# A change to a kernel

A Trainium2 kernel in Tile. Each change is traced through the code before it is run; then its result is given, and at the end why.

## The inputs

From the reference program:

~~~python
kernel_name = 'mk_adj_resnorm_d4_adj_128_b6d986'
~~~

The reference program's inputs, by name, type and shape:

~~~text
x: float32 [16, 1024, 128]
adj: float32 [16, 1024, 1024]
nodemask: bool [16, 1024]
L0_gnn_Wv: float32 [128, 128]
L0_gnn_bv: float32 [128]
L0_gnn_Wk: float32 [128, 128]
L0_gnn_bk: float32 [128]
L0_gnn_Wq: float32 [128, 128]
L0_gnn_bq: float32 [128]
L1_gnn_W: float32 [256, 128]
L1_gnn_b: float32 [128]
L2_gnn_W1: float32 [128, 256]
L2_gnn_b1: float32 [256]
L2_gnn_W2: float32 [256, 128]
L2_gnn_b2: float32 [128]
L2_gnn_eps: float32 [1]
L3_gnn_Wr1: float32 [128, 128]
L3_gnn_Wx1: float32 [128, 128]
L3_gnn_b1: float32 [128]
L3_gnn_g1: float32 [128]
L3_gnn_be1: float32 [128]
L3_gnn_Wr2: float32 [128, 128]
L3_gnn_Wx2: float32 [128, 128]
L3_gnn_b2: float32 [128]
L3_gnn_g2: float32 [128]
L3_gnn_be2: float32 [128]
L3_gnn_Wr3: float32 [128, 128]
L3_gnn_Wx3: float32 [128, 128]
L3_gnn_b3: float32 [128]
L3_gnn_g3: float32 [128]
L3_gnn_be3: float32 [128]
L3_gnn_Wl: float32 [384, 128]
L3_gnn_bl: float32 [128]
~~~

## The kernel

This version passes the check below. Parts that the changes do not touch are left out, as marked.

~~~python
from contextlib import ExitStack
import numpy as np
import concourse.bass as bass
from concourse import mybir
from concourse._compat import with_exitstack
from concourse.masks import make_identity
F32 = mybir.dt.float32
F32R = mybir.dt.float32r
BF = mybir.dt.bfloat16
F8 = mybir.dt.float8e4
U8 = mybir.dt.uint8
AF = mybir.ActivationFunctionType
ALU = mybir.AluOpType
PSUM = bass.MemoryType.PSUM
DRAM = bass.MemoryType.DRAM
B, N, D, H2 = 16, 1024, 128, 256
P = 128
T = N // P
GS = 7
# ... lines 20 to 26 stand in the diff
LOWEST = -(2.0**100)
MAGIC = 2.0**23
CLAMP_HI = 90000000000000.0
PENALTY = 2.0**100
LN_EPS = 1e-5
def subset_tables():
    s = np.arange(P)
    lit = np.zeros((CH, GC, P), np.float32)
    for j in range(CH):
        lit[j, j // GS] = np.where((s >> (j % GS)) & 1, 1.0, -1.0)
    size = sum((s >> k) & 1 for k in range(GS))
    return lit, (1.0 - size).astype(np.float32).reshape(P, 1)
@with_exitstack
def tile_graph_layers(ctx: ExitStack, tc, a, out):
    nc = tc.nc
    x, adj, adjT = a["x"], a["adj"], a["adjT"]
    halves = (slice(0, 512), slice(512, 1024))
# ... lines 44 to 54 stand in the diff
    make_identity(nc, ident_b)
    penalty = consts.tile([P, P], BF, name="penalty")
    nc.vector.tensor_scalar_mul(penalty, ident, PENALTY)
    ones = consts.tile([P, P], F32, name="ones")
    nc.vector.memset(ones, 1.0)
    ones_b = consts.tile([P, P], BF, name="ones_b")
    nc.vector.memset(ones_b, 1.0)
    mhalf = consts.tile([P, T], F32, name="mhalf")
    nc.vector.memset(mhalf, -0.5)
    lit = consts.tile([CH, GC, P], F8, name="lit")
    nc.gpsimd.dma_start(out=lit, in_=a["lit"])
    one_less = consts.tile([P, 1], F32, name="one_less")
    nc.sync.dma_start(out=one_less, in_=a["one_less"])
    def weight(name, shape=(P, P), how=None, pool=consts):
        t = pool.tile(list(shape), F32, name="w_" + name)
        src = a[name] if how is None else a[name].rearrange(how[0], **how[1])
        nc.scalar.dma_start(out=t, in_=src)
        return t
    def column(name, n=1, pool=consts):
        return weight(name, (P, n), ("(c p) -> p c", {"p": P}), pool)
    def row(name, pool=consts):
        return weight(name, (1, P), ("(o f) -> o f", {"o": 1}), pool)
    WqT, WkT, WvT = (weight(f"L0_gnn_W{c}T") for c in "qkv")
    bq, bk, bv = column("L0_gnn_bq"), column("L0_gnn_bk"), row("L0_gnn_bv")
    W01 = weight("L1_gnn_W", (P, 2, P), ("(c p) o -> p c o", {"p": P}))
    b01 = column("L1_gnn_b")
    Wd = consts.tile([P, P], F32, name="Wd")
    nc.vector.tensor_sub(Wd, W01[:, 0, :], W01[:, 1, :])
    W1, b1 = weight("L2_gnn_W1", (P, H2)), column("L2_gnn_b1", 2)
    W2 = weight("L2_gnn_W2", (P, 2, P), ("(c p) o -> p c o", {"p": P}))
    b2 = row("L2_gnn_b2")
# ... lines 86 to 91 stand in the diff
    pm = bank("pm")
    for t in range(T):
        nc.tensor.transpose(pm[:, t * B:(t + 1) * B], half_mask[:, t * P:(t + 1) * P], ident[:B, :B])
    nc.vector.tensor_copy(nm.rearrange("p t b -> p (t b)"), pm[:, :T * B])
    nc.vector.tensor_scalar(half_mask, half_mask, 0.5, None, op0=ALU.mult)
    half_rows = consts.tile([P, K, Q], F32, name="half_rows")
    for b in range(B):
        q, g = divmod(b, G)
        nc.gpsimd.dma_start(out=half_rows[g * R:(g + 1) * R, :, q],
                            in_=a["nodemask"][b].rearrange("(k r) -> r k", r=R))
    nc.vector.tensor_scalar(half_rows, half_rows, 0.5, None, op0=ALU.mult)
    of_graph = consts.tile([P, G], F32, name="of_graph")
    nc.vector.tensor_reduce(of_graph, ident.rearrange("p (g r) -> p g r", g=G), axis=mybir.AxisListType.X, op=ALU.add)
    above = consts.tile([P, Q, R], BF, name="above")
    nc.vector.memset(above, 1.0)
    running = consts.tile([P, Q, R], BF, name="running")
    nc.vector.memset(running, 1.0)
    nc.vector.memset(running[:, :, 0:1], 0.0)
    for g in range(G):
        nc.gpsimd.affine_select(out=above[g * R:(g + 1) * R], in_=above[g * R:(g + 1) * R], pattern=[[0, Q], [1, R]],
# ... lines 112 to 117 stand in the diff
    removed_T = dram.tile([K, P, Q, N], BF, name="removed_T")
    def transposed(dst, src):
        for h in range(2):
            p = bank("ptr")
# ... lines 122 to 136 stand in the diff
        gp.tensor_add(mean, st[:, :, 1], st[:, :, 4])
        gp.tensor_sub(apart, st[:, :, 1], st[:, :, 4])
        gp.tensor_scalar(mean, mean, -0.5, 0.0, op0=ALU.mult, op1=ALU.add)
        gp.tensor_mul(apart, apart, apart)
        gp.tensor_add(var, st[:, :, 2], st[:, :, 5])
        gp.tensor_scalar(var, var, 1.0 / D, LN_EPS, op0=ALU.mult, op1=ALU.add)
        gp.tensor_scalar(apart, apart, 0.25, 0.0, op0=ALU.mult, op1=ALU.add)
        gp.tensor_add(var, var, apart)
        gp.tensor_tensor(rs, var, mhalf, op=ALU.pow)
        gp.tensor_mul(mean, mean, rs)
# ... lines 147 to 314 stand in the diff
            hit = dil.tile([B, R, R], BF, name="hit")
            nc.gpsimd.memset(hit, 0.0)
            def load(k):
                own = slice(k * R, (k + 1) * R)
                E = dil.tile([P, Q, N], U8, name="E", bufs=2)
                for g in range(G):
                    nc.gpsimd.dma_start(out=E[g * R:(g + 1) * R], in_=adj_q[g, own])
                gone_T = None
                if k > 1:
                    gone_T = dil.tile([P, Q, N], BF, name="gone_T")
                    for q in range(Q):
                        nc.sync.dma_start(out=gone_T[:, q, :(k - 1) * R],
                                          in_=removed_T[k, :, q, :(k - 1) * R])
                counts = dil.tile([P, 5, Q], F32, name="counts", bufs=2)
                nc.gpsimd.memset(counts, 0.0)
                V = dil.tile([B, R, R], BF, name="V", bufs=2)
                return E, V, gone_T, counts
            def prepare(k, E, V, gone_T, counts):
                own = slice(k * R, (k + 1) * R)
                square = dil.tile([P, Q, R], BF, name="square")
                nc.vector.tensor_copy(square, E[:, :, own])
                square_T = dil.tile([P, Q, R], BF, name="square_T")
                nc.vector.transpose(square_T.rearrange("p q m -> p (q m)"), square.rearrange("p q m -> p (q m)"))
                upper = dil.tile([P, Q, R], BF, name="upper")
                nc.vector.tensor_mul(upper, square, above)
                nc.vector.tensor_reduce(counts[:, 3, :], square, axis=axis, op=ALU.add)
                yield
                U = dil.tile([P, Q, R], BF, name="U")
                nc.vector.tensor_tensor_scan(U.rearrange("p q m -> p (q m)"), running.rearrange("p q m -> p (q m)"),
                                             upper.rearrange("p q m -> p (q m)"), 0.0, op0=ALU.mult, op1=ALU.add)
# ... lines 345 to 347 left out
                far = dil.tile([P, Q, R], F32, name="far")
                nc.vector.scalar_tensor_tensor(far, U, FAR, upper, op0=ALU.add, op1=ALU.mult)
                Vp = dil.tile([P, Q, R], BF, name="Vp")
                nc.vector.tensor_scalar(Vp, far, -1.0, FAR, op0=ALU.mult, op1=ALU.add)
                Vd = dram.tile([B, R, R], BF, name=f"above{k}")
                for g in range(G):
                    nc.sync.dma_start(out=Vd.rearrange("(q g) n m -> g n q m", g=G)[g], in_=Vp[g * R:(g + 1) * R])
                nc.sync.dma_start(out=V, in_=Vd)
                yield
                for q in range(Q):
                    if k > 1:
                        nc.vector.scalar_tensor_tensor(
                            E[:, q, :(k - 1) * R], E[:, q, :(k - 1) * R], 1.0, gone_T[:, q, :(k - 1) * R],
                            op0=ALU.mult, op1=ALU.is_gt, accum_out=counts[:, 0, q:q + 1])
                    if k < K - 1:
                        junk = dil.tile([P, N], U8, name="junk")
                        nc.scalar.activation(junk[:, :N - (k + 1) * R], E[:, q, (k + 1) * R:], AF.Copy,
                                             accum_out=counts[:, 1, q:q + 1])
                    yield
            now, last_T = load(0), None
            for _ in prepare(0, *now):
                pass
            for k in range(K):
                E, V, _, counts = now
                own = slice(k * R, (k + 1) * R)
                if k:
                    prev = slice((k - 1) * R, k * R)
                    nc.vector.tensor_tensor(E[:, :, prev], E[:, :, prev], last_T[:, :, 0, :], op=ALU.is_gt)
                    nc.vector.tensor_reduce(counts[:, 2, :], E[:, :, prev], axis=axis, op=ALU.add)
# ... lines 377 to 388 stand in the diff
                nc.vector.scalar_tensor_tensor(rest, p[:B, R:2 * R], 0.5, half_mask[:, own], op0=ALU.add, op1=ALU.mult)
# ... lines 390 to 396 stand in the diff
                        next(ahead, None)
                    m = slice(k * R + n, k * R + n + 1)
                    mine = low[:, n:n + 1]
                    sc = small.tile([B, 6], F32, name="sc")
                    half, sf, none, at, to = (sc[:, i:i + 1] for i in range(5))
                    gp.tensor_scalar(half, mine, half_mask[:, m], rest[:, n:n + 1], op0=ALU.mult, op1=ALU.add)
                    gp.tensor_scalar(sf, half, MAGIC, -MAGIC, op0=ALU.add, op1=ALU.add)
                    gp.tensor_scalar(sf, half, 5.5, sf, op0=ALU.is_gt, op1=ALU.mult)
                    gp.tensor_scalar(none, half, 1.0, FAR, op0=ALU.is_le, op1=ALU.mult)
                    gp.tensor_sub(at, mine, sf)
                    gp.tensor_scalar(to, at, sf, none, op0=ALU.subtract, op1=ALU.subtract)
                    last = small.tile([B, R], F32, name="last_rank")
                    gp.tensor_scalar(hit[:, n, n + 1:], V[:, n, n + 1:], at, None, op0=ALU.is_equal)
# ... lines 410 to 430 stand in the diff
                nc.vector.tensor_scalar(sf, half, MAGIC, -MAGIC, op0=ALU.add, op1=ALU.add)
                scale = dil.tile([P, Q], F32, name="scale")
                nc.vector.tensor_scalar(scale, half, 5.5, None, op0=ALU.is_gt)
                nc.vector.tensor_mul(sf, sf, scale)
                centre = dil.tile([P, Q], F32, name="centre")
                nc.vector.tensor_scalar_mul(centre, sf, -1.5)
                width = dil.tile([P, Q], F32, name="width")
                nc.vector.tensor_scalar(width, half, 1.0, -1.0, op0=ALU.is_gt, op1=ALU.add)
                nc.vector.scalar_tensor_tensor(width, sf, 0.5, width, op0=ALU.mult, op1=ALU.add)
# ... lines 440 to 452 stand in the diff
                                                       op0=ALU.is_equal, op1=ALU.mult)
                        nc.sync.dma_start(out=removed[k, :, q - 1, :], in_=gone)
                        if after:
                            nc.vector.transpose(last_T[:, q - 1].rearrange("p k r -> p (k r)"),
                                                gone[:, (k + 1) * R:])
# ... lines 458 to 526 stand in the diff
    hidden = [[dram.tile([P, N], F32, name=f"hidden{l}_{b}") for b in range(B)] for l in range(2)]
    degree = [dram.tile([N], F32, name=f"degree{b}") for b in range(B)]
    share = [dram.tile([N], F32, name=f"share{b}") for b in range(B)]
    there = [dram.tile([N], BF, name=f"there{b}") for b in range(B)]
    def rows_bank(name):
        return psum.tile([P, 4, D], F32, tag="subset", name=name, bufs=2)
    def load_edges(b):
        gone = ep.tile([P, T, N], F8, name="gone_all")
        q, g = divmod(b, G)
        rows = removed[:, g * R:(g + 1) * R, q, :].rearrange("(c k) r i -> k r c i", c=T)
        for k in range(P // R):
            nc.gpsimd.dma_start(out=gone[k * R:(k + 1) * R], in_=rows[k])
        near = ep.tile([P, T, N], F8, name="near", bufs=2)
        nc.gpsimd.dma_start(out=near, in_=adjT[b].rearrange("(c p) i -> p c i", p=P))
        return gone, near
    def edges(b):
        gone, near = load_edges(b)
        for c in range(T):
            for h, s in enumerate(halves):
                p = bank("pgone")
# ... lines 547 to 553 left out
        for s in halves:
            p = bank("pdeg")
            for c in range(T):
                nc.tensor.matmul(p, ones_b, near[:, c, s], start=(c == 0), stop=(c == T - 1))
            nc.scalar.copy(deg[:, s], p[0:1, :])
# ... lines 559 to 562 left out
    def settle(b, d):
        z = ep.tile([T, P], BF, name="there_t")
# ... lines 565 to 568 left out
        nc.sync.dma_start(out=share[b].rearrange("(t i) -> t i", t=T), in_=d)
    def load_share(b):
        part = sb.tile([P, N], F32, name="share")
        nc.sync.dma_start(out=part, in_=share[b].partition_broadcast(P))
        return part
    def expanded(near):
        m = []
        for c in range(T):
            m.append(sb.tile([P, N], F32R, name="m", bufs=10))
            nc.scalar.copy(m[c], near[:, c, :])
        return m
    def convolve(src, m, part):
        high = sb.tile([P, T, D], F32R, name="high3")
        nc.scalar.copy(high, src)
        low = sb.tile([P, T, D], F32R, name="low3")
        nc.vector.tensor_sub(low, src, high.bitcast(F32))
        pa = wide("pagg")
        for c in range(T):
            for k, piece in enumerate((high, low)):
                for s in halves:
                    nc.tensor.matmul(pa[:, s], piece[:, c, :], m[c][:, s],
                                     start=(c == 0 and k == 0), stop=(c == T - 1 and k == 1))
        u = sb.tile([P, N], F32, name="u")
        nc.vector.tensor_mul(u, pa, part)
        return u
    def sage(b, u, h, z, weights):
        wr, wx, bias, extra = weights
        po = wide("po")
        for s in halves:
# ... lines 598 to 602 left out
        nc.scalar.activation(o, po, AF.Identity, bias=bias)
# ... lines 604 to 629 left out
    def in_rows(p):
        left = sb.tile([3, P], F32, name="left3")
# ... lines 632 to 634 left out
        for i in range(3):
            part = sb.tile([3, P], BF, name="part3")
# ... lines 637 to 642 left out
    def batchnorm(l, stats):
        mv = sb.tile([P, 2], F32, name="mv")
        nc.vector.bn_aggr(out=mv, in_=stats.rearrange("p c s -> p (c s)"))
        st = sb.tile([P, 2], F32, name="st")
        scale, shift = st[:, 0:1], st[:, 1:2]
# ... lines 648 to 654 left out
        if l < 2:
# ... lines 656 to 661 left out
            bias = sb.tile([P, 1], F32, name="bias_s", bufs=2)
# ... lines 663 to 677 left out
    ep, ahead = None, {}
    Wr = Wx = bs = gs = bes = Wl = bl = None
    def first_edges():
        nonlocal ep, Wr, Wx, bs, gs, bes, Wl, bl
        ep = ctx.enter_context(tc.tile_pool(name="ep", bufs=1, side="right"))
# ... lines 683 to 686 left out
        ahead[0] = edges(0)
        settle(0, ahead[0][1])
        ahead[1] = edges(1)
# ... lines 690 to 692 left out
    sb = ctx.enter_context(tc.tile_pool(name="sb", bufs=1))
# ... lines 694 to 698 left out
    for b in range(B):
        x0 = sb.tile([P, T, D], F32, name="h", bufs=2)
        nc.sync.dma_start(out=x0, in_=x3[b])
        part = load_share(b)
# ... lines 703 to 721 left out
    for b in range(B):
        near = ep.tile([P, T, N], F8, name="near", bufs=2)
        nc.sync.dma_start(out=near, in_=kept[b])
        part = load_share(b)
# ... lines 726 to 747 left out
        nc.scalar.activation(o, p, AF.Identity, bias=pl)
# ... lines 749 to 784 left out
~~~

## The check

Each version is built for the chip and then run in the instruction-level simulator with its race detector on. The run must end, and the outputs must be finite and agree with the reference within bounds. A version can fail by a data race, a semaphore race, a deadlock, NaN or inf, wrong values, a read of memory that it has not written, or a refusal by the build. The simulator fills memory that was never written with NaN and refuses most reads of bytes that still belong to an earlier tile. Tile gives a tile its slot at its first write; tiles of one tag take their slots in the order in which the code first writes them, while other ready work may be reordered; a deadlock over slots is found when the kernel is built.

## Change 1, to the kernel above

~~~diff
--- before.py
+++ after.py
@@ -20,7 +20,7 @@
 CH = 126
 GC = CH // GS
 NG = -(-N // GS)
-TG = 21
+TG = 12
 R, G = 32, 4
 K, Q = N // R, B // G
 FAR = 2.0**16
@@ -44,11 +44,13 @@
     consts = ctx.enter_context(tc.tile_pool(name="consts", bufs=1))
     dram = ctx.enter_context(tc.tile_pool(name="dram", bufs=1, space=DRAM))
     small = ctx.enter_context(tc.tile_pool(name="small", bufs=3))
-    psum = ctx.enter_context(tc.tile_pool(name="psum", bufs=2, space=PSUM))
+    psum = None
     def wide(name, tag="wide", bufs=2):
         return psum.tile([P, N], F32, tag=tag, name=name, bufs=bufs)
     def bank(name, dtype=F32):
         return psum.tile([P, 2048 // (2 if dtype == BF else 4)], dtype, tag="bank", name=name, bufs=2)
+    setup = ctx.enter_context(ExitStack())
+    psum = setup.enter_context(tc.tile_pool(name="psum0", bufs=2, space=PSUM))
     ident = consts.tile([P, P], F32, name="ident")
     make_identity(nc, ident)
     ident_b = consts.tile([P, P], BF, name="ident_b")
@@ -86,6 +88,24 @@
     eps1 = consts.tile([P, 1], F32, name="eps1")
     nc.scalar.dma_start(out=eps1, in_=a["L2_gnn_eps"].partition_broadcast(P))
     nc.vector.tensor_scalar_add(eps1, eps1, 1.0)
+    def in_three(v, name):
+        p = bank("p3")
+        nc.tensor.matmul(p[:, :P], ones[0:1, :], v, start=True, stop=True)
+        left = temp.tile([3, P], F32, name="left_b")
+        nc.vector.tensor_copy(left, p[:3, :P])
+        e = consts.tile([3, P], BF, name=name)
+        nc.vector.memset(e, 0.0)
+        for i in range(3):
+            part = temp.tile([3, P], BF, name="part_b")
+            nc.vector.tensor_copy(part, left)
+            if i < 2:
+                nc.vector.tensor_sub(left, left, part)
+            nc.vector.scalar_tensor_tensor(e, part, ident[:3, i:i + 1], e, op0=ALU.mult, op1=ALU.add)
+        return e
+    def four(v):
+        return v.unsqueeze(1).to_broadcast([3, 4, P])
+    with tc.tile_pool(name="temp", bufs=2) as temp:
+        bv3, b23 = in_three(bv, "bv3"), in_three(b2, "b23")
     half_mask = consts.tile([B, N], F32, name="half_mask")
     nc.gpsimd.dma_start(out=half_mask, in_=a["nodemask"])
     nm = consts.tile([P, T, B], F32, name="nm")
@@ -112,6 +132,7 @@
                                 compare_op=ALU.is_gt, fill=0.0, base=0, channel_multiplier=-1)
     of_row = consts.tile([P, R], F32, name="of_row")
     nc.vector.tensor_reduce(of_row, ident.rearrange("p (g r) -> p r g", g=G), axis=mybir.AxisListType.X, op=ALU.add)
+    setup.close()
     X = {}
     x3 = [dram.tile([P, T, D], F32, name=f"x3_{b}") for b in range(B)]
     removed = dram.tile([K, P, Q, N], BF, name="removed")
@@ -122,15 +143,12 @@
             for t in range(4):
                 nc.tensor.transpose(p[:, t * P:(t + 1) * P], src[:, 4 * h + t, :], ident)
             nc.scalar.copy(dst[:, halves[h]], p)
-    def product(lhsT, rhs, name):
-        p = wide(name)
-        for s in halves:
-            nc.tensor.matmul(p[:, s], lhsT, rhs[:, s], start=True, stop=True)
-        return p
     def layernorm(dst, src):
         st = small.tile([P, T, 6], F32, name="ln_st")
         for t in range(T):
             nc.vector.bn_stats(out=st[:, t, :], in_=src[:, t, :])
+        norm_rows(dst, src, st)
+    def norm_rows(dst, src, st):
         mv = small.tile([P, 4, T], F32, name="ln_mv")
         mean, apart, var, rs = (mv[:, i, :] for i in range(4))
         gp = nc.gpsimd
@@ -147,168 +165,204 @@
         for t in range(T):
             gp.tensor_scalar(dst[:, t, :], src[:, t, :], rs[:, t:t + 1], mean[:, t:t + 1],
                              op0=ALU.mult, op1=ALU.add)
-    def split(pool, src, left):
-        parts = [pool.tile([P, T, D], BF, name=f"part{k}") for k in range(3)]
-        for k in range(3):
-            nc.scalar.copy(parts[k], left if k else src)
-            if k < 2:
-                nc.vector.tensor_sub(left, left if k else src, parts[k])
-        return parts
-    def aggregate(parts, m, name):
-        p = wide(name)
-        for s in halves:
-            for c in range(T):
-                for k in range(3):
-                    nc.tensor.matmul(p[:, s], parts[k][:, c, :], m[:, c, s],
-                                     start=(c == 0 and k == 0), stop=(c == T - 1 and k == 2))
-        return p
     def behind(ins, start):
         for i in nc.cur_bb.bb.instructions[start:]:
             tc.add_manual_dep(i, ins.name, mybir.DependencyInfo(
                 mybir.DependencyClass.NoSync, mybir.DependencyReason.SCHED_ONLY), reason="pace")
     def layers_012():
+        nonlocal psum
+        right = es.enter_context(ExitStack())
+        psums = es.enter_context(ExitStack())
+        psum = psums.enter_context(tc.tile_pool(name="psumA", bufs=1, space=PSUM))
         apool = es.enter_context(tc.tile_pool(name="apool", bufs=1))
         w4 = es.enter_context(tc.tile_pool(name="w4", bufs=1))
-        right = es.enter_context(ExitStack())
         dil = right.enter_context(tc.tile_pool(name="dil", bufs=1, side="right"))
         w2 = right.enter_context(tc.tile_pool(name="w2", bufs=1, side="right"))
-        def attention(b, An):
+        AX = mybir.AxisListType.X
+        happened, streams = {}, []
+        def ask(engine, cost, take=False, give=False, same=False, delay=1, after=None, third=False, urgent=False):
+            return engine, cost, take, give or urgent and None, 0 if same else delay, after, third
+        def shared(name):
+            return psum.tile([P, 512], F32, tag="shared", name=name, bufs=1)
+        def tables_bank(name):
+            return psum.tile([P, 512], F32, tag="tables", name=name, bufs=1)
+        def norm(dst, src):
+            st = small.tile([P, T, 6], F32, name="ln_st")
+            for t in range(T):
+                yield ask("V", 0.29, same=True)
+                nc.vector.bn_stats(out=st[:, t, :], in_=src[:, t, :])
+            yield ask("Pool", 0)
+            norm_rows(dst, src, st)
+        def columns_of(dst, src, first=1):
+            for h in range(2):
+                yield ask("PE", 0.44, take=True, delay=1 if h else first)
+                p = shared("ptr")
+                for t in range(4):
+                    nc.tensor.transpose(p[:, t * P:(t + 1) * P], src[:, 4 * h + t, :], ident)
+                yield ask("A", 0.59, give=True, same=True)
+                nc.scalar.copy(dst[:, halves[h]], p)
+        def product_of(lhsT, rhs, dst, func, bias, delay=1):
+            for h, s in enumerate(halves):
+                yield ask("PE", 0.86, take=True, delay=1 if h else delay)
+                p = shared("pp")
+                nc.tensor.matmul(p, lhsT, rhs[:, s], start=True, stop=True)
+                yield ask("A", 0.6, give=True, same=True)
+                if bias is None:
+                    nc.scalar.copy(dst[:, s], p)
+                else:
+                    nc.scalar.activation(dst[:, s], p, func, bias=bias)
+        def scores(b):
             xT = w4.tile([P, N], F32, name="xT")
-            transposed(xT, X[b])
+            yield from columns_of(xT, X[b])
             qT = w4.tile([P, N], F32, name="qT")
+            yield from product_of(WqT, xT, qT, AF.Relu, bq)
             kT = w4.tile([P, N], F32, name="kT")
-            for w, bias, dst in ((WqT, bq, qT), (WkT, bk, kT)):
-                nc.scalar.activation(dst, product(w, xT, "pqk"), AF.Relu, bias=bias)
+            yield from product_of(WkT, xT, kT, AF.Relu, bk)
+            yield ask("Pool", 0)
             nc.gpsimd.tensor_scalar(kT, kT, -1.0, 0.0, op0=ALU.mult, op1=ALU.add)
-            v = w4.tile([P, T, D], F32, name="v")
-            pv = wide("pv").rearrange("p (t d) -> p t d", d=D)
+            v = values[b] = w4.tile([P, T, D], F32, name="v")
+            for h in range(2):
+                yield ask("PE", 1.1, take=True)
+                pv = shared("pv").rearrange("p (t d) -> p t d", d=D)
+                nc.tensor.matmul(pv, ones_b[:3, :], four(bv3), start=True, stop=False)
+                for t in range(4):
+                    nc.tensor.matmul(pv[:, t, :], xT[:, (4 * h + t) * P:(4 * h + t + 1) * P], WvT,
+                                     start=False, stop=(t == 3))
+                yield ask("A", 0.6, give=True, same=True)
+                nc.scalar.activation(v[:, 4 * h:4 * h + 4, :], pv, AF.Relu)
             for t in range(T):
-                nc.tensor.matmul(pv[:, t, :], xT[:, t * P:(t + 1) * P], WvT, start=True, stop=False)
-                nc.tensor.matmul(pv[:, t, :], ones[0:1, :], bv, start=False, stop=True)
-            nc.scalar.activation(v, pv, AF.Relu)
-            yield
-            y = w4.tile([P, T, D], F32, name="y")
-            for t in range(T):
+                yield ask("A", 1.05)
                 off = w4.tile([P, N], BF, name="off", tag="pen")
-                nc.scalar.activation(off, An[:, t, :], AF.Identity, bias=ones[:, 0:1], scale=-1.0)
-                psc = wide("psc")
-                for s in halves:
-                    nc.tensor.matmul(psc[:, s], qT[:, t * P:(t + 1) * P], kT[:, s], start=True, stop=False)
-                    nc.tensor.matmul(psc[:, s], penalty, off[:, s], start=False, stop=True)
+                nc.scalar.activation(off, An[b][:, t, :], AF.Identity, bias=ones[:, 0:1], scale=-1.0)
                 e = w4.tile([P, N], F32, name="e", bufs=2)
+                tops = small.tile([P, 2], F32, name="tops")
+                for h, s in enumerate(halves):
+                    yield ask("PE", 1.07, take=True)
+                    psc = shared("psc")
+                    nc.tensor.matmul(psc, qT[:, t * P:(t + 1) * P], kT[:, s], start=True, stop=False)
+                    nc.tensor.matmul(psc, penalty, off[:, s], start=False, stop=True)
+                    yield ask("V", 0.66, give=True, same=True)
+                    nc.vector.tensor_scalar(e[:, s], psc, -CLAMP_HI, None, op0=ALU.max, op1=ALU.min,
+                                            accum_out=tops[:, h:h + 1])
+                yield ask("V", 0.1, same=True)
                 top = small.tile([P, 1], F32, name="top")
-                nc.vector.tensor_scalar(e, psc, -CLAMP_HI, None, op0=ALU.max, op1=ALU.min, accum_out=top)
+                nc.vector.tensor_tensor(top, tops[:, 0:1], tops[:, 1:2], op=ALU.min)
+                yield ask("A", 1.1)
                 total = small.tile([P, 1], F32, name="total")
                 nc.scalar.activation(e, e, AF.Exp, bias=top, scale=-1.0, accum_out=total)
+                exps[b, t] = e, total
+                happened["e", b, t] = now
+            yield ask("A", 0.01, after=("X1", b), delay=5)
+            xT = w4.tile([P, N], F32, name="xT1", tag="xT")
+            yield from columns_of(xT, X[b])
+            q = w4.tile([P, NG * GS], F32, name="q", bufs=2)
+            nc.gpsimd.memset(q[:, N:], LOWEST)
+            yield from product_of(W01[:, 1, :], xT, q[:, :N], None, None)
+            qs[b] = q
+            happened["q", b] = now
+            p = ps[b] = w4.tile([P, N], F32, name="p", bufs=2)
+            yield from product_of(Wd, xT, p, AF.Identity, b01)
+        def attend(b):
+            for t in range(T):
+                yield ask("PE", 0.01, after=("e", b, t))
+                if t == 0:
+                    y = w4.tile([P, T, D], F32, name="y0", tag="xT")
+                e, total = exps.pop((b, t))
                 eT = w4.tile([P, T, P], F32, name="eT")
                 for h in range(2):
-                    p = bank("pe")
+                    yield ask("PE", 0.44, take=True, same=(h == 0))
+                    p = shared("pe")
                     for c in range(4):
                         nc.tensor.transpose(p[:, c * P:(c + 1) * P],
                                             e[:, (4 * h + c) * P:(4 * h + c + 1) * P], ident)
+                    yield ask("A", 0.59, give=True, same=True)
                     nc.scalar.copy(eT[:, 4 * h:4 * h + 4, :].rearrange("p c i -> p (c i)"), p)
-                pav = bank("pav")
+                yield ask("PE", 1.76, third=True)
+                pav = tables_bank("pav")[:, :D]
                 for c in range(T):
-                    nc.tensor.matmul(pav[:, :D], eT[:, c, :], v[:, c, :], start=(c == 0), stop=(c == T - 1))
+                    nc.tensor.matmul(pav, eT[:, c, :], values[b][:, c, :], start=(c == 0), stop=(c == T - 1))
+                yield ask("V", 0.4, same=True, urgent=True)
                 share = small.tile([P, 1], F32, name="share")
                 nc.vector.reciprocal(share, total)
-                nc.vector.scalar_tensor_tensor(y[:, t, :], pav[:, :D], share, X[b][:, t, :],
-                                               op0=ALU.mult, op1=ALU.add)
-                yield
-            layernorm(X[b], y)
-        def project(b):
-            xT = w4.tile([P, N], F32, name="xT1")
-            transposed(xT, X[b])
-            q = w4.tile([P, NG * GS], F32, name="q", bufs=2)
-            nc.scalar.copy(q[:, :N], product(W01[:, 1, :], xT, "pq"))
-            nc.vector.memset(q[:, N:], LOWEST)
-            p = w4.tile([P, N], F32, name="p", bufs=2)
-            nc.scalar.activation(p, product(Wd, xT, "pp"), AF.Identity, bias=b01)
-            return q, p
-        last = done = None
-        def look_up(g, best, parts, hot):
-            pg = wide("pg")
-            for s in halves:
-                for k, part in enumerate(parts):
-                    nc.tensor.matmul(pg[:, s], part, hot[:, s], start=(k == 0), stop=(k == 1))
-            if g == 0:
-                return nc.vector.tensor_copy(best, pg).ins
-            return nc.vector.tensor_max(best, best, pg).ins
-        def max_conv(b, q, p, AT, between):
-            nonlocal last, done
-            qg = q.rearrange("o (g s) -> o g s", s=GS)
-            best = w4.tile([P, N], F32, name="best", bufs=2)
-            for g0 in range(0, NG, TG):
-                sub = w2.tile([P, TG, P], F32, name="sub")
-                nc.vector.memset(sub[:, :, 0:1], LOWEST)
-                for k in range(GS):
-                    n = 1 << k
-                    nc.vector.tensor_max(sub[:, :, n:2 * n], sub[:, :, 0:n],
-                                         qg[:, g0:g0 + TG, k:k + 1].to_broadcast([P, TG, n]))
-                for g in range(g0, g0 + TG):
-                    at = (g - g0) % 3
-                    if at == 0:
-                        pt = bank("pt")
-                        for k in range(3):
-                            nc.tensor.transpose(pt[:, k * P:(k + 1) * P], sub[:, g - g0 + k, :], ident)
-                        high = w2.tile([P, 3 * P], F32R, name="high", bufs=2)
-                        nc.scalar.copy(high, pt[:, :3 * P])
-                        low = w2.tile([P, 3 * P], F32R, name="low", bufs=2)
-                        nc.vector.tensor_sub(low, pt[:, :3 * P], high.bitcast(F32))
-                    c, r = divmod(g, GC)
-                    hot = w2.tile([P, N], F32R, name="hot", bufs=2)
-                    for s in halves:
-                        pm = psum.tile([P, 512], F32, tag="subset", name="pm", bufs=2)
-                        nc.tensor.matmul(pm, lit[:, r, :], AT[c][:, s], start=True, stop=True)
-                        nc.scalar.activation(hot[:, s], pm, AF.Relu, bias=one_less)
-                    if last is not None:
-                        done = look_up(*last)
-                    last = g, best, [t[:, at * P:(at + 1) * P] for t in (high, low)], hot
-                    between(g, done)
-            return best
-        def finish(b, best, p):
-            nonlocal last
-            if last is not None and last[1] is best:
-                look_up(*last)
-                last = None
+                nc.vector.scalar_tensor_tensor(y[:, t, :], pav, share, X[b][:, t, :], op0=ALU.mult, op1=ALU.add)
+            yield from norm(X[b], y)
+            happened["X1", b] = now
+        def rest(b):
+            best, p = bests.pop(b), ps.pop(b)
+            yield ask("V", 1.2)
             nc.vector.tensor_add(best, best, p)
+            yield ask("A", 1.06)
             nc.scalar.activation(best, best, AF.Relu)
-            y = w4.tile([P, T, D], F32, name="y1", tag="xT1")
+            y = w4.tile([P, T, D], F32, name="y1", tag="y")
             for h in range(2):
-                pt = bank("ph")
+                yield ask("PE", 0.44, take=True)
+                pt = shared("ph")
                 for t in range(4):
                     nc.tensor.transpose(pt[:, t * P:(t + 1) * P],
                                         best[:, (4 * h + t) * P:(4 * h + t + 1) * P], ident)
+                yield ask("V", 0.66, give=True, same=True)
                 nc.vector.tensor_add(y[:, 4 * h:4 * h + 4, :], X[b][:, 4 * h:4 * h + 4, :],
                                      pt.rearrange("p (t d) -> p t d", d=D))
-            layernorm(X[b], y)
-        def gin(b, An):
-            xT = w4.tile([P, N], F32, name="xT")
-            transposed(xT, X[b])
-            parts = split(w4, X[b], w4.tile([P, T, D], F32, name="left", tag="e", bufs=2))
-            yield
-            pa = aggregate(parts, An, "pa")
-            hT = w4.tile([P, N], F32, name="hT", tag="pen")
-            nc.vector.scalar_tensor_tensor(hT, xT, eps1, pa, op0=ALU.mult, op1=ALU.add)
-            yield
+            yield from norm(X[b], y)
+            xT = w4.tile([P, N], F32, name="xT2")
+            yield from columns_of(xT, X[b], first=5)
+            left = w4.tile([P, T, D], F32, name="left", tag="y")
+            parts = w4.tile([P, 3, T, D], BF, name="parts")
+            for k in range(3):
+                yield ask("A", 1.05)
+                nc.scalar.copy(parts[:, k], left if k else X[b])
+                if k < 2:
+                    yield ask("V", 1.22)
+                    nc.vector.tensor_sub(left, left if k else X[b], parts[:, k])
+            hT = w4.tile([P, N], F32, name="hT")
+            for h, s in enumerate(halves):
+                for c in range(T):
+                    yield ask("PE", 0.65, take=(c == 0), same=(c > 0))
+                    if c == 0:
+                        pa = shared("pa")
+                    for k in range(3):
+                        nc.tensor.matmul(pa, parts[:, k, c, :], An[b][:, c, s], start=(c == 0 and k == 0),
+                                         stop=(c == T - 1 and k == 2))
+                yield ask("V", 0.66, give=True, same=True)
+                nc.vector.scalar_tensor_tensor(hT[:, s], xT[:, s], eps1, pa, op0=ALU.mult, op1=ALU.add)
+            del An[b]
             zT = []
-            for k, name in ((0, "qT"), (1, "kT")):
-                z = w4.tile([P, N], F32, name=name)
-                nc.scalar.activation(z, product(W1[:, k * P:(k + 1) * P], hT, "pz"), AF.Relu, bias=b1[:, k:k + 1])
+            for k, tag in ((0, "xT2"), (1, "parts")):
+                z = w4.tile([P, N], F32, name=f"z{k}", tag=tag)
+                yield from product_of(W1[:, k * P:(k + 1) * P], hT, z, AF.Relu, b1[:, k:k + 1])
                 zT.append(z)
-                yield
-            py = wide("py").rearrange("p (t d) -> p t d", d=D)
             y = w4.tile([P, T, D], F32, name="y")
-            for t in range(T):
-                nc.tensor.matmul(py[:, t, :], ones[0:1, :], b2, start=True, stop=False)
-                for k in range(2):
-                    nc.tensor.matmul(py[:, t, :], zT[k][:, t * P:(t + 1) * P], W2[:, k, :],
-                                     start=False, stop=(k == 1))
-                nc.vector.scalar_tensor_tensor(y[:, t, :], py[:, t, :], nm[:, t, b:b + 1], X[b][:, t, :],
-                                               op0=ALU.mult, op1=ALU.add)
-            yield
-            layernorm(X[b], y)
+            for h in range(2):
+                q = slice(4 * h, 4 * h + 4)
+                for half in range(2):
+                    yield ask("PE", 1.0, take=(half == 0), same=(half == 1))
+                    if half == 0:
+                        py = shared("py").rearrange("p (t d) -> p t d", d=D)
+                        nc.tensor.matmul(py, ones_b[:3, :], four(b23), start=True, stop=False)
+                    for t in range(2 * half, 2 * half + 2):
+                        own = slice((4 * h + t) * P, (4 * h + t + 1) * P)
+                        for k in range(2):
+                            nc.tensor.matmul(py[:, t, :], zT[k][:, own], W2[:, k, :],
+                                             start=False, stop=(t == 3 and k == 1))
+                yield ask("V", 0.65, give=True, same=True)
+                nc.vector.tensor_mul(y[:, q, :], py, nm[:, q, b].unsqueeze(2).to_broadcast([P, 4, D]))
+                yield ask("V", 0.65)
+                nc.vector.tensor_add(y[:, q, :], y[:, q, :], X[b][:, q, :])
+            yield from norm(X[b], y)
             nc.sync.dma_start(out=x3[b], in_=X[b])
+        def tables_of(b):
+            for g0 in range(0, NG, TG):
+                n_g = min(TG, NG - g0)
+                yield ask("V", 0.1, after=("q", b))
+                qg = qs[b].rearrange("o (g s) -> o g s", s=GS)
+                sub = subs[b, g0] = w2.tile([P, TG, P], F32, name="sub", bufs=2)
+                nc.vector.memset(sub[:, :n_g, 0:1], LOWEST)
+                for k in range(GS):
+                    n = 1 << k
+                    yield ask("V", 0.06 + n * n_g / 960, same=True)
+                    nc.vector.tensor_max(sub[:, :n_g, n:2 * n], sub[:, :n_g, 0:n],
+                                         qg[:, g0:g0 + n_g, k:k + 1].to_broadcast([P, n_g, n]))
+                happened["sub", b, g0] = now
         def dilation():
             adj_q = adj.rearrange("(q g) n m -> g n q m", g=G)
             axis = mybir.AxisListType.X
@@ -377,12 +431,11 @@
                 spread = dil.tile([P, 5, Q, G], F32, name="spread")
                 nc.vector.tensor_mul(spread, counts.unsqueeze(3).to_broadcast([P, 5, Q, G]),
                                      of_graph.unsqueeze(1).unsqueeze(1).to_broadcast([P, 5, Q, G]))
-                p = bank("pc")
+                p = tables_bank("pc")
                 for c, slots in enumerate(((0, 2, 3), (1, 4))):
                     for i in slots:
                         nc.tensor.matmul(p[:B, c * R:(c + 1) * R], spread[:, i].rearrange("p q g -> p (q g)"), of_row,
                                          start=(i == slots[0]), stop=(i == slots[-1]))
-                yield 1
                 low = dil.tile([B, R], F32, name="low_counts")
                 nc.vector.tensor_copy(low, p[:B, 0:R])
                 rest = dil.tile([B, R], F32, name="rest")
@@ -390,7 +443,7 @@
                 if k + 1 < K:
                     following = load(k + 1)
                     ahead = prepare(k + 1, *following)
-                yield 1
+                yield 1, 0.5
                 gp = nc.gpsimd
                 for n in range(R - 1):
                     if n % 4 == 3 and k + 1 < K:
@@ -410,21 +463,21 @@
                     gp.tensor_scalar(last[:, n + 1:], V[:, n, n + 1:], to, None, op0=ALU.is_le)
                     gp.tensor_add(hit[:, n, n + 1:], hit[:, n, n + 1:], last[:, n + 1:])
                     gp.tensor_sub(low[:, n + 1:], low[:, n + 1:], hit[:, n, n + 1:])
-                    yield 1.6
+                    yield 1.35, 0.06
                 hit_d = dram.tile([B, R, R], BF, name=f"hit{k}")
                 nc.sync.dma_start(out=hit_d, in_=hit)
                 hit_p = dil.tile([P, Q, R], BF, name="hit_p")
                 for g in range(G):
                     nc.sync.dma_start(out=hit_p[g * R:(g + 1) * R],
                                       in_=hit_d.rearrange("(q g) n m -> g n q m", g=G)[g])
-                yield B * NG / K - 61.1
+                yield B * NG / K - 61.85, 0
                 hit_T = dil.tile([P, Q, R], BF, name="hit_T")
                 nc.vector.transpose(hit_T.rearrange("p q m -> p (q m)"), hit_p.rearrange("p q m -> p (q m)"))
                 nc.vector.tensor_tensor(E[:, :, own], E[:, :, own], hit_T, op=ALU.is_gt)
                 nc.vector.tensor_reduce(counts[:, 3, :], E[:, :, own], axis=axis, op=ALU.add)
                 num = dil.tile([P, Q], F32, name="num")
                 nc.vector.tensor_reduce(num, counts[:, 0:4, :].rearrange("p s q -> p q s"), axis=axis, op=ALU.add)
-                yield 1
+                yield 1, 0.5
                 half = dil.tile([P, Q], F32, name="half")
                 nc.vector.scalar_tensor_tensor(half, num, 0.5, half_rows[:, k, :], op0=ALU.add, op1=ALU.mult)
                 sf = dil.tile([P, Q], F32, name="sf")
@@ -440,13 +493,14 @@
                 after = K - 1 - k
                 if after:
                     last_T = dil.tile([P, Q, after, R], BF, name="last_T")
-                yield 1
+                yield 1, 0.5
                 ranks = [None] * Q
                 for q in range(Q + 1):
                     if q < Q:
                         rank = ranks[q] = dil.tile([P, N], F32, name="rank", bufs=2)
                         nc.vector.tensor_tensor_scan(rank, E[:, q, :], E[:, q, :], 0.0, op0=ALU.add, op1=ALU.max)
                         nc.scalar.activation(rank, rank, AF.Abs, bias=centre[:, q:q + 1], scale=scale[:, q:q + 1])
+                    yield 1.7, 2.3 * (q < Q)
                     if q:
                         gone = dil.tile([P, N], BF, name="gone", bufs=2)
                         nc.vector.scalar_tensor_tensor(gone, ranks[q - 1], width[:, q - 1:q], E[:, q - 1, :],
@@ -458,69 +512,152 @@
                             if after > 1:
                                 nc.sync.dma_start(out=removed_T[k + 2:, :, q - 1, own].rearrange("k p r -> p k r"),
                                                   in_=last_T[:, q - 1, 1:, :])
-                    yield 1.5
+                    yield 1.7, 1.9 * (q > 0)
                 if after:
                     now = following
         def load_x(b):
             X[b] = apool.tile([P, T, D], F32, name="X", bufs=3)
             nc.sync.dma_start(out=X[b], in_=x[b].rearrange("(t p) d -> p t d", p=P))
         def load_rows(b):
-            An = apool.tile([P, T, N], F8, name="An", bufs=2)
-            nc.gpsimd.dma_start(out=An, in_=adj[b].rearrange("(t p) m -> p t m", p=P))
-            return An
-        def load_columns(b):
-            AT = []
-            for c in range(T + 1):
+            An[b] = apool.tile([P, T, N], F8, name="An", bufs=3)
+            nc.gpsimd.dma_start(out=An[b], in_=adj[b].rearrange("(t p) m -> p t m", p=P))
+        def load_columns(at):
+            b, c = divmod(at, T + 1)
+            if b < B:
                 rows = min(CH, N - c * CH)
-                t = apool.tile([CH, N], F8, name="AT", bufs=2 * T + 2)
+                t = AT[at] = apool.tile([CH, N], F8, name="AT", bufs=4)
                 if rows < CH:
                     nc.gpsimd.memset(t, 0.0)
                 nc.gpsimd.dma_start(out=t[:rows], in_=adjT[b, c * CH:c * CH + rows])
-                AT.append(t)
-            return AT
+        An, AT, subs, qs, ps, values, exps, bests, hots, tables = ({} for _ in range(10))
+        now, bank_free = 0, 0
+        pending = {}
+        ROOM = {"PE": 0.6, "A": 0.6, "V": 0.85, "Pool": 9.0}
+        room = dict.fromkeys(ROOM, 0.0)
+        def start(stream, first=False):
+            pending[stream] = [next(stream, None), -9]
+            streams.insert(0 if first else len(streams), stream)
+        def advance(engines):
+            nonlocal bank_free
+            for stream in list(streams):
+                while True:
+                    what, at = pending[stream]
+                    if what is None:
+                        streams.remove(stream)
+                        break
+                    engine, cost, take, give, delay, after, third = what
+                    if (engine not in engines or now < at + delay or room[engine] <= 0 and give is False or (take and now < bank_free)
+                            or after and now <= happened.get(after, now) or third and now % 3):
+                        break
+                    room[engine] -= cost
+                    if take:
+                        bank_free = 1 << 30
+                    if give:
+                        bank_free = now + 1
+                    pending[stream] = [next(stream, None), now]
+        def count(s, h):
+            b, g = divmod(s, NG)
+            c, r = divmod(g, GC)
+            if h == 0:
+                hots[s] = w2.tile([P, N], F32R, name="hot", bufs=3)
+            pm = psum.tile([P, 512], F32, tag="subset", name="pm", bufs=2)
+            nc.tensor.matmul(pm, lit[:, r, :], AT[b * (T + 1) + c][:, halves[h]], start=True, stop=True)
+            nc.scalar.activation(hots[s][:, halves[h]], pm, AF.Relu, bias=one_less)
+        def table(s):
+            b, g = divmod(s, NG)
+            g0 = g - g % TG
+            assert ("sub", b, g0) in happened, (s, [(x.__name__, pending[x]) for x in streams], room)
+            pt = tables_bank("pt")[:, :3 * P]
+            for k in range(3):
+                nc.tensor.transpose(pt[:, k * P:(k + 1) * P], subs[b, g0][:, g - g0 + k, :], ident)
+            high = w2.tile([P, 3 * P], F32R, name="high", bufs=2)
+            nc.scalar.copy(high, pt)
+            tables[s] = pt, high
+        def low_part(s):
+            pt, high = tables[s]
+            low = w2.tile([P, 3 * P], F32R, name="low", bufs=2)
+            nc.vector.tensor_sub(low, pt, high.bitcast(F32))
+            tables[s] = high, low
+        def look_up(s, h, pg):
+            at = s % 3
+            for k, part in enumerate(tables[s - at]):
+                nc.tensor.matmul(pg[:, halves[h]], part[:, at * P:(at + 1) * P], hots[s][:, halves[h]],
+                                 start=(k == 0), stop=(k == 1))
+        def slot(s, last):
+            nonlocal now, due
+            now = s
+            for e in ROOM:
+                room[e] = min(room[e] + ROOM[e], 2 * ROOM[e])
+            b, g = divmod(s, NG)
+            if s >= 0 and g == 0:
+                bests[b] = w4.tile([P, N], F32, name="best", bufs=2)
+                if b + 1 < B:
+                    start(tables_of(b + 1), True)
+                    load_x(b + 1)
+                    load_rows(b + 1)
+                    start(attend(b + 1))
+                    start(scores(b + 1))
+                if b:
+                    start(rest(b - 1))
+            if s >= 0 and g % GC == 0:
+                load_columns(b * (T + 1) + g // GC + 2)
+            advance(("PE",))
+            ahead = s + 2 if s + 2 < last else None
+            pg = psum.tile([P, N], F32, tag="wide", name="pg", bufs=2) if s >= 0 else None
+            for h in range(2):
+                if ahead is not None:
+                    count(ahead, h)
+                if s >= 0:
+                    look_up(s, h, pg)
+            if ahead is not None and ahead % 3 == 0:
+                table(ahead)
+            if (s + 1) % 3 == 0 and s + 1 < last:
+                low_part(s + 1)
+            advance(("A", "V", "Pool"))
+            if s >= 0:
+                while due <= s and s % 3 != 1:
+                    after, cost = next(dilate, (B * NG, 0))
+                    due += after
+                    room["V"] -= cost
+                if g == 0:
+                    nc.vector.tensor_copy(bests[b], pg)
+                else:
+                    nc.vector.tensor_max(bests[b], bests[b], pg)
+                hots.pop(s)
         dilate = dilation()
         due = 0.0
-        def others(b):
-            if b:
-                finish(b - 1, *ended[b - 1])
-                yield 3
-                for _ in gin(b - 1, An.pop(b - 1)):
-                    yield 3
-            if b + 1 < B:
-                load_x(b + 1)
-                An[b + 1] = load_rows(b + 1)
-                AT[b + 1] = load_columns(b + 1)
-                yield 6
-                for _ in attention(b + 1, An[b + 1]):
-                    yield 9
-                qp[b + 1] = project(b + 1)
-            yield NG
         load_x(0)
-        An, AT, qp, ended = {0: load_rows(0)}, {0: load_columns(0)}, {}, {}
-        for _ in attention(0, An[0]):
+        load_rows(0)
+        for at in range(2):
+            load_columns(at)
+        front, back = scores(0), attend(0)
+        for t in range(T):
+            while ("e", 0, t) not in happened:
+                next(front)
+            for what in back:
+                if what[5] == ("e", 0, t + 1):
+                    break
+        for _ in front:
             pass
-        qp[0] = project(0)
-        for b in range(B):
-            rest, turn = others(b), 0
-            def between(g, ins):
-                nonlocal due, turn
-                while due <= b * NG + g:
-                    start = len(nc.cur_bb.bb.instructions)
-                    due += next(dilate, B * NG)
-                    if ins is not None:
-                        behind(ins, start)
-                while turn <= g:
-                    turn += next(rest)
-            q, p = qp.pop(b)
-            ended[b] = max_conv(b, q, p, AT.pop(b), between), p
-            for _ in rest:
-                pass
-        finish(B - 1, *ended[B - 1])
+        first = tables_of(0)
+        while ("sub", 0, 0) not in happened:
+            next(first)
+        start(first, True)
+        with tc.manual_schedule(engines={mybir.EngineType.PE, mybir.EngineType.Activation, mybir.EngineType.DVE,
+                                         mybir.EngineType.Pool}):
+            for s in range(-2, B * NG):
+                slot(s, B * NG)
+        assert not streams, streams
+        last = rest(B - 1)
+        for _ in range(15):
+            next(last)
         for _ in dilate:
             pass
         right.close()
-        for _ in gin(B - 1, An[B - 1]):
+        for _ in last:
             pass
+        psums.close()
+        psum = ctx.enter_context(tc.tile_pool(name="psum", bufs=2, space=PSUM))
         first_edges()
     kept = [dram.tile([P, T, N], F8, name=f"kept{b}") for b in range(B)]
     around = [dram.tile([P, N], F32, name=f"around{b}") for b in range(B)]
~~~

### Trace

1. Inventory, in diff order.
 - `TG` goes from 21 to 12.
 - PSUM opens as `psum0` under `setup`, is closed before `X = {}`, reopens as `psumA` in `layers_012`, and reopens as `psum` before `first_edges`.
 - `in_three` builds `bv3` and `b23`, [3,128] BF, through pool `temp`.
 - `product`, `split` and `aggregate` go; `norm_rows` is split out of `layernorm`.
 - `layers_012` becomes generators (`scores`, `attend`, `rest`, `tables_of`) driven by `advance` and `slot`. It has tags `shared`, `tables`, `subset`, `wide`, and `sub` becomes `bufs=2`.
 - `dilation` yields pairs and takes `tables_bank("pc")`.
 - `An` has 3 slots and `AT` has 4.
 - The main loop runs under `tc.manual_schedule` for PE, Activation, DVE and Pool.

2. PSUM space. In `psumA`, `shared` is 1 bank, `tables` 1, `subset` 2, and `wide` 2 tiles of 4096 bytes, so 4 banks: 8 in all, the chip's count. The last `psum` has `bank` 2, `wide` 4, `subset` 2, again 8. `psums.close()` comes before the reopening, so the sets do not add.

3. Does `in_three` read anything unwritten? `p[:3, :P]` is filled by the matmul with `ones[0:1, :]`, `e` by `memset`, and `part` by a copy. Row i of `e` gets part i by `ident[:3, i:i + 1]`. The three BF parts sum to the bias through `ones_b[:3, :]`. The operand `four(bv3)` is [3,4,128], 512 columns, which is one bank. The first matmul covers that bank with `start=True`, the four after it have `start=False`, and every column is already set, so they add. This is sound and the operands are legal.

4. Names. `due` and `now` are bound in `layers_012`, so `nonlocal` resolves. `dilation` has its own local `now`, `rest` and `last`. What `ask` returns at index 5 is `after`, which the warm-up compares with `("e", 0, t + 1)`. For t=0 the loop stops at `("e",0,1)`; for t=7 it exhausts `attend(0)`, setting `("X1", 0)` before `front` goes on. No undefined name appears in the printed lines.

5. Columns. `GC` is 18 and `NG` is 147, so c runs 0 to 8. At g=0 the call loads index 9b+2; at g=144 it loads 9b+10, the second chunk of the next graph. `count` works two slots ahead and needs at most the next chunk. Four `AT` slots hold that window.

6. Can `scores` overtake `attend` by two `e` tiles (`bufs=2`)? `attend` is started first, so it precedes `scores` in `streams`. Its copies carry `give=True` and its V work carries `urgent`, so `room` does not stop those. The `third` wait lasts at most a few slots, while a `scores` round needs about four. The printed pacing keeps `e` in step, though no line proves it for every graph.

7. Now `sub`, also `bufs=2`. What holds `tables_of` back once both slots are full? Its gate is `yield ask("V", 0.1, after=("q", b))`, and `("q", 0)` was set in the warm-up. That line tests that q exists, not that an earlier `sub` was consumed. The other asks are `same=True` with only a V cost. So, once q exists and beyond the gate's own delay of one slot, V `room` is the sole pace.

8. Warm-up by hand. The `while ("sub", 0, 0) not in happened` loop fills chunk 0 and leaves `first` at the gate of g0=12. Then `start(first, True)` calls `next` once: `sub` for g0=12 gets its `memset`, and both slots are now taken. The stream waits at k=0 of that chunk.

9. Costs for n_g=12 are 0.0725, 0.085, 0.11, 0.16, 0.26, 0.46 and 0.86.
 - Slot -2: V room 0.85. Asks k=0 to 4 use 0.6875, leaving 0.1625; k=5 brings it to -0.2975.
 - Slot -1: room is 0.5525, k=6 passes, room is -0.3075, and `("sub",0,12)` is set. The gate for g0=24 has delay 1.
 - Slot 0: room is 0.5425 and `now` is 0. The gate passes: `at` is -1, and `happened["q",0]` is 0.

10. That last item needs a check. `scores(0)` ran with `now` 0, so `happened["q", 0]` is 0 and `now <= happened` is true at slot 0. The gate is therefore shut at slot 0 and opens at slot 1, correcting step 9. `due` starts at 0.0, so at slot 0 `dilate` runs at least once. Its first yield is `1, 0.5`; `due` becomes 1 and the room falls by 0.5. By slot 1 the room is 0.5425 - 0.5 + 0.85, about 0.89, less whatever other V streams took. `tables_of(0)` stands behind only `tables_of(1)`, which waits for q of graph 1. So `nc.vector.memset(sub[:, :n_g, 0:1], LOWEST)` for g0=24 is emitted in slot 1.

11. Who frees its slot? It needs the buffer of chunk 0, read by `nc.tensor.transpose(..., subs[b, g0][:, g - g0 + k, :], ident)` in `table(0)`, `table(3)`, `table(6)` and `table(9)`. `table(ahead)` runs with ahead = s+2: slot -2, 1, 4 and 7. So the DVE memset of slot 1 waits for PE work of slot 7.

12. Does PE reach slot 7 meanwhile? `table(3)` is traced in slot 1 before the `advance(("A", "V", "Pool"))`. Its `pt` lies in the single `tables` bank, whose DVE reader is `low_part(3)`, issued in slot 2 because (2+1)%3 is 0. That `tensor_sub` stands behind the blocked memset in DVE order. `table(6)` in slot 4 needs the same bank, so it waits for `low_part(3)`. `table(9)` stands behind `table(6)`. The ring is: memset of g0=24, `table(9)`, `table(6)`, `low_part(3)`, memset of g0=24. A second ring runs through `pg`: two `wide` tiles, drained only by DVE `tensor_max` of slots 1 onward.

13. Could reordering undo it? The loop lies in `tc.manual_schedule(engines={... DVE ...})`, which by its name and argument keeps the written order on these four engines. Its body is not printed. With that written order kept on DVE, a blocked memset holds what follows. Later chunks repeat the overrun: a chunk costs about 2.1 of V room, some three slots, while its use takes twelve.

14. Remaining places. The `assert ("sub", b, g0) in happened` holds, since the stream runs too early, not too late. `right.close()` comes while `last` still needs only `shared`, `w4` and `apool`. SBUF totals cannot be formed from the printed lines.

15. Weighing. Bias splitting, banks and columns hold up. The fault met first is that `tables_of` claims a third `sub` with two slots, before the readers that would free one. It arises in the first slots on any schedule that keeps the written order. The forecast is a slot deadlock found while the kernel is built; the reservation is the unseen behaviour of the manual schedule.

Verdict before the run: it deadlocks (chance of passing: 12 in 100).

### Result

The version deadlocked.

~~~text
DeadlockException: Deadlock detected!
Tile X_8815 (needed by I-8816, InstDMACopy from kernel.py::520) is waiting for a slot of tag 'X' (without tag= or offset=, a tile's tag is its name) of pool 'apool' (bufs=3); all of that tag's slots are held by X_346, X_4782, X_825.
Tile sub_934 (needed by I-935, InstMemset from kernel.py::359) is waiting for a slot of tag 'sub' (without tag= or offset=, a tile's tag is its name) of pool 'w2' (bufs=2); all of that tag's slots are held by sub_782, sub_791.
Tile pg_978 (needed by I-983, InstMatmult from kernel.py::584) is waiting for a slot of tag 'wide' of pool 'psumA' (bufs=2); all of that tag's slots are held by pg_916, pg_947.
If the tiles on a line above must be live at the same time, raise bufs= for their tag or give some of them another tag.
  line 918, in kernel: with _tile.TileContext(nc) as tc:
~~~

## Trying a fix

Steps 7 to 12 found it. The memset for `sub_934` is the third claim by `tables_of`; `sub_782` and `sub_791` are chunks 0 and 12. `pg_978`, behind `pg_916` and `pg_947`, is step 12's second ring, and `X_8815` is likely a later wait. The claim needs a gate on its readers.

~~~diff
--- before.py
+++ after.py
@@ -232,5 +232,5 @@
                 nc.scalar.activation(v[:, 4 * h:4 * h + 4, :], pv, AF.Relu)
             for t in range(T):
-                yield ask("A", 1.05)
+                yield ask("A", 1.05, after=("eT", b, t - 2) if t > 1 else None)
                 off = w4.tile([P, N], BF, name="off", tag="pen")
                 nc.scalar.activation(off, An[b][:, t, :], AF.Identity, bias=ones[:, 0:1], scale=-1.0)
@@ -245,5 +245,5 @@
                     nc.vector.tensor_scalar(e[:, s], psc, -CLAMP_HI, None, op0=ALU.max, op1=ALU.min,
                                             accum_out=tops[:, h:h + 1])
-                yield ask("V", 0.1, same=True)
+                yield ask("V", 0.1, same=True, urgent=True)
                 top = small.tile([P, 1], F32, name="top")
                 nc.vector.tensor_tensor(top, tops[:, 0:1], tops[:, 1:2], op=ALU.min)
@@ -278,4 +278,5 @@
                     yield ask("A", 0.59, give=True, same=True)
                     nc.scalar.copy(eT[:, 4 * h:4 * h + 4, :].rearrange("p c i -> p (c i)"), p)
+                happened["eT", b, t] = now
                 yield ask("PE", 1.76, third=True)
                 pav = tables_bank("pav")[:, :D]
@@ -354,5 +355,8 @@
             for g0 in range(0, NG, TG):
                 n_g = min(TG, NG - g0)
-                yield ask("V", 0.1, after=("q", b))
+                chunk = b * -(-NG // TG) + g0 // TG
+                yield ask("V", 0.1, after=("q", b), urgent=True)
+                if chunk > 1:
+                    yield ask("V", 0, same=True, after=("used", chunk - 2), urgent=True)
                 qg = qs[b].rearrange("o (g s) -> o g s", s=GS)
                 sub = subs[b, g0] = w2.tile([P, TG, P], F32, name="sub", bufs=2)
@@ -360,5 +364,5 @@
                 for k in range(GS):
                     n = 1 << k
-                    yield ask("V", 0.06 + n * n_g / 960, same=True)
+                    yield ask("V", 0.06 + n * n_g / 960, same=True, urgent=True)
                     nc.vector.tensor_max(sub[:, :n_g, n:2 * n], sub[:, :n_g, 0:n],
                                          qg[:, g0:g0 + n_g, k:k + 1].to_broadcast([P, n_g, n]))
@@ -574,4 +578,6 @@
             nc.scalar.copy(high, pt)
             tables[s] = pt, high
+            if g + 3 >= min(g0 + TG, NG):
+                happened["used", b * -(-NG // TG) + g0 // TG] = now
         def low_part(s):
             pt, high = tables[s]
~~~

Each `sub` claim now follows the last table of the chunk two before it. Chunk 0 of the next graph opens at g=140 and is needed at g=145, so its V asks are urgent and cannot miss the assert for want of room. A like gate keeps `e` within two tiles. The new risk is that urgent work starves `norm`, so that q comes too late. Unprinted lines, SBUF totals and the other one-slot tags could hide a second fault. Chance of passing: 66 in 100.

The patched version deadlocked.

~~~text
DeadlockException: Deadlock detected!
Tile X_8724 (needed by I-8725, InstDMACopy from kernel.py::524) is waiting for a slot of tag 'X' (without tag= or offset=, a tile's tag is its name) of pool 'apool' (bufs=3); all of that tag's slots are held by X_346, X_4708, X_825.
If the tiles on a line above must be live at the same time, raise bufs= for their tag or give some of them another tag.
  line 924, in kernel: with _tile.TileContext(nc) as tc:
~~~

### A second try, on top of the first

The run shows the first fault gone: no `sub` or `wide` line is left. A second one, already among the first message's lines, shows. `X_8724` is graph 3's tile, loaded at g=0 of graph 2; `X_346`, `X_825` and `X_4708` are those of graphs 0, 1 and 2. With no other slot awaited, `rest(0)` must still use `X[0]` beyond slot 294. `scores(3)` starts in that slot and puts transposes of `X[3]` in the kept PE order, ahead of the work that frees `X[0]`. The change's line `ROOM = {...}` allots PE 88 a graph, against about 69 asked, with `rest` last in line and stalled by V room; no line makes `rest` end in time. A repair needs room for `rest`, plus gates: `scores` behind the third `rest` back, and `rest` behind the previous one, whose one-slot tags it shares.

~~~diff
--- before.py
+++ after.py
@@ -213,4 +213,6 @@
                     nc.scalar.activation(dst[:, s], p, func, bias=bias)
         def scores(b):
+            if b > 2:
+                yield ask("PE", 0, after=("rested", b - 3))
             xT = w4.tile([P, N], F32, name="xT")
             yield from columns_of(xT, X[b])
@@ -291,5 +293,5 @@
         def rest(b):
             best, p = bests.pop(b), ps.pop(b)
-            yield ask("V", 1.2)
+            yield ask("V", 1.2, after=("rested", b - 1) if b else None)
             nc.vector.tensor_add(best, best, p)
             yield ask("A", 1.06)
@@ -352,4 +354,5 @@
             yield from norm(X[b], y)
             nc.sync.dma_start(out=x3[b], in_=X[b])
+            happened["rested", b] = now
         def tables_of(b):
             for g0 in range(0, NG, TG):
@@ -537,5 +540,5 @@
         now, bank_free = 0, 0
         pending = {}
-        ROOM = {"PE": 0.6, "A": 0.6, "V": 0.85, "Pool": 9.0}
+        ROOM = {"PE": 0.9, "A": 0.9, "V": 1.3, "Pool": 9.0}
         room = dict.fromkeys(ROOM, 0.0)
         def start(stream, first=False):
~~~

With PE room 0.9 and V room 1.3 a slot, `rest` should end within its graph's 147 slots, and the gates keep `X` and the tags `y`, `hT`, `xT2` and `parts` in order if it does not. No yield is added to `rest`, so the 15 steps of the tail hold. Denser side work stays behind the `eT` and `used` gates. The risks are a late `rest` that holds `An`, and faults that the deadlock hid, such as a space total in unprinted lines. Chance of passing: 64 in 100.

The patched version passed the check.

The run confirms that the two tries together cure the build's deadlock; the patched version was not run on a chip. It gives up the change's `ROOM` pacing for PE, Activation and DVE. "A repair needs room for `rest`, plus gates" is not proven; nor is "stalled by V room". The transposes of `X[3]` come in slot 294 at the earliest. `An` still lacks a gate on `rest`.

## Why change 1 failed

The rule comes from `bufs=2` and the written order that `tc.manual_schedule` keeps: the `memset` of a third `sub` must not stand in the DVE order ahead of DVE work on which the last reader of the chunk two back depends. The gate on `happened["used", ...]`, set in `table`, puts the `memset` behind that reader, which is enough, and the written order itself changes. Before the change one `sub` was refilled only after the loop had written every transpose of its last chunk.

A wait on `X` stayed when the ring of `sub` was gone. The first try also made more V asks urgent, so no run shows whether the change's own pacing would have ended `rest(0)` too late. Its rule is the same over graphs. With `bufs=3`, `load_x(b + 1)` needs the tile of graph b-2, so nothing that reads the new tile may stand in an engine's kept order ahead of work that `rest(b - 2)` still needs for its last use of the old one. Before the change `for _ in rest: pass` drained `others(b)`, with `finish` and `gin` of graph b-1 in it, before the next graph began. The patched version gates `scores` on `("rested", b - 3)`.

On a chip. The build stops while the instructions are being ordered, so no program exists and nothing reaches a chip.

The trace in hindsight. Steps 8, 10 and 11 decided the first fault: two slots full, memset in slot 1, readers up to slot 7. Step 9 has a false statement, "The gate passes" at slot 0, which step 10 itself corrects. Step 12's second ring, through `pg`, is the one reported; PE stops at slot 3, before the `table(6)` of slot 4 that its first ring names. The result settles step 13's doubt about the written order.

No step looked at `X`, the second fault: the trace never asked whether `rest` ends before the load two graphs later. Step 6 on `e` rested partly on a guess about pace, and whether `e` would have locked without its gate was not run. Its "V work carries `urgent`" is true of the per-tile ask only: the `bn_stats` asks of `norm` carry neither `urgent` nor `give`. Step 14's claim for the assert was not proved for later graphs. Its "needs only `shared`, `w4` and `apool`" is false: the fifteenth `next(last)` stops at the Pool ask of `norm`, so `norm_rows` still takes `ln_mv` from `small` after `right.close()`. That pool stays open, so this does no harm.

To carry over. When a hand-ordered schedule emits work by a cost budget, compare, for each tag, the slot where the tile beyond `bufs` is first written with the slot where the oldest tile is last read, across loop rounds too. If no younger tile of that tag frees its slot sooner, and the write, or a reader of the new tile, stands earlier in an engine's fixed order and that last read depends on later work of the same engine, the order locks.
